# A change to a kernel

A Trainium2 kernel in raw Bass. Each change is traced through the code before it is run; then its result is given, and at the end why.

## The inputs

From the reference program:

~~~python
kernel_name = 'mk_xattn_ffn_d2_seqx_r4_843b65'
~~~

The reference program's inputs, by name, type and shape:

~~~text
x: float32 [2, 512, 256]
ctx_1024: float32 [2, 1024, 256]
fside_Bx16xSxS2_0: float32 [2, 16, 512, 1024]
fside_SxS2_0: float32 [512, 1024]
mask_1x1xSxS2_bk1: bool [1, 1, 512, 1024]
mask_BxS2_bf0: bool [2, 1024]
L0_xattn_Wq: float32 [256, 256]
L0_xattn_bq: float32 [256]
L0_xattn_Wk: float32 [256, 256]
L0_xattn_bk: float32 [256]
L0_xattn_Wv: float32 [256, 256]
L0_xattn_bv: float32 [256]
L0_xattn_Wo: float32 [256, 256]
L0_xattn_bo: float32 [256]
L0_ffn_router_w: float32 [256, 8]
L0_ffn_w0_kernel: float32 [8, 256, 1368]
L0_ffn_w1_kernel: float32 [8, 256, 1368]
L0_ffn_wo_kernel: float32 [8, 1368, 256]
L1_xattn_Wq: float32 [256, 256]
L1_xattn_bq: float32 [256]
L1_xattn_Wk: float32 [256, 256]
L1_xattn_bk: float32 [256]
L1_xattn_Wv: float32 [256, 256]
L1_xattn_bv: float32 [256]
L1_xattn_Wo: float32 [256, 256]
L1_xattn_bo: float32 [256]
L1_ffn_conf_w: float32 [8, 256]
L1_ffn_conf_b: float32 [8]
L1_ffn_gate_w: float32 [8, 1024, 256]
L1_ffn_up_w: float32 [8, 1024, 256]
L1_ffn_down_w: float32 [8, 256, 1024]
L1_ffn_wealth: float32 [8]
~~~

## The kernel

This version passes the check below. Parts that the changes do not touch are left out, as marked.

~~~python
from contextlib import ExitStack, contextmanager
import concourse.bass as bass
from concourse import mybir
F32 = mybir.dt.float32
BF16 = mybir.dt.bfloat16
U8 = mybir.dt.uint8
U32 = mybir.dt.uint32
I32 = mybir.dt.int32
ALU = mybir.AluOpType
ACT = mybir.ActivationFunctionType
AX = mybir.AxisListType
P = 128
B, SQ, SK, D = 2, 512, 1024, 256
NH, DH = 16, 16
TOK = B * SQ
NT = TOK // P
DT = D // P
QT = SQ // P
KT = SK // P
HG = 4
# ... lines 21 to 27 stand in the diff
Q_PARTS = (0, 0, 1, 0, 2, 1)
STACK = 6 * DH
N_DMA = 12
PADROW = STACK
MROW = STACK + 1
ROWS = STACK + 4
AHEAD = 12
NU = NG * B
class Prog:
    def __init__(self, nc, t):
        self.nc, self.t, self.sems = nc, t, []
    def sem(self, name):
        s = self.nc.alloc_semaphore(name=name)
        self.sems.append(s)
        return s
# ... lines 43 to 51 left out
    def sb(self, ctx, name, shape, dt):
        return ctx.enter_context(self.nc.sbuf_tensor(name, shape, dt))
    def banks(self, ctx, name, n):
        return ctx.enter_context(self.nc.psum_tensor(name, [P, n, 512], F32))
class FirstLoads:
    def __init__(self, pr, c):
        self.pr = pr
# ... lines 59 to 64 left out
        self.w_in = [pr.sem(f"wkv_in{l}") for l in range(2)]
        self.ctx_in = [pr.sem(f"ctx_in{i}") for i in range(4)]
        self.id_zero, self.id_done = pr.sem("id_zero"), pr.sem("id_done")
    def tokens(self, sp):
        for i in range(2):
            half = slice(i * NT // 2, (i + 1) * NT // 2)
            sp.dma_start(self.pr.x[:, half], self.pr.t["x"].rearrange("(t p) d -> p t d", p=P)[:, half]
                         ).then_inc(self.x_in[i], 16)
    def context(self, sp):
        t = self.pr.t
        for l in range(2):
            sp.dma_start(self.wk[:, l], t[f"wkT{l}"].rearrange("(t p) n -> p t n", p=P)).then_inc(self.w_in[l], 16)
            sp.dma_start(self.bk[:, l], t[f"bk{l}"]).then_inc(self.w_in[l], 16)
# ... lines 78 to 82 left out
            sp.dma_start(self.wv[:, l], t[f"wvT{l}"].rearrange("(t p) n -> p t n", p=P)).then_inc(self.w_in[l], 16)
            sp.dma_start(self.bv[:, l], t[f"bv{l}"].partition_broadcast(P)).then_inc(self.w_in[l], 16)
    def identities(self, pool):
        pr, nc = self.pr, self.pr.nc
        nc.gpsimd.memset(pr.ident[:], 0.0).then_inc(self.id_zero, 1)
# ... lines 88 to 90 left out
        nc.gpsimd.affine_select(out=pr.ident[:], in_=pr.ident[:], compare_op=ALU.not_equal, fill=1.0,
                                base=0, pattern=[[-1, P]], channel_multiplier=1).then_inc(self.id_done, 1)
        nc.gpsimd.affine_select(out=pr.lower[:], in_=pr.lower[:], compare_op=ALU.is_gt, fill=0.0,
                                base=0, pattern=[[1, P]], channel_multiplier=-1).then_inc(self.id_done, 1)
        pool.wait_ge(self.id_done, 2)
        nc.gpsimd.tensor_copy(pr.ident_bf[:], pr.ident[:]).then_inc(self.id_done, 1)
        for p in range(3):
            blk = slice(32 * p, 32 * p + 32)
            pool.wait_ge(self.id_done, 3 + p)
            nc.gpsimd.tensor_copy(pr.ident3[blk], pr.ident[blk, blk]).then_inc(self.id_done, 1)
        pool.wait_ge(self.id_done, 6)
def passed(eng, step):
    eng.sem_inc(step, 1)
class RowPass:
    def __init__(self, pr, c, l, m, tag):
        self.pr, self.l, self.m = pr, l, m
        self.junk = pr.sb(c, f"junk{tag}", [P, 2, 512], F32)
        self.ps = pr.banks(c, f"s_ps{tag}", 2)
        self.ready, self.done = pr.sem(f"s_ready{tag}"), pr.sem(f"mx_done{tag}")
        self.step = pr.sem(f"row_step{tag}")
    def scores(self, pe, jobs):
        for u, j in jobs:
            i, b = divmod(u, B)
            h, half, qt = j // 8, j % 8 // 4, j % 4
            pe.wait_ge(self.done, u * 32 + j + 1)
            pe.matmul(self.ps[:, j % 2], stack(self.pr.Q[b], MROW, i % 2, h, slice(qt * P, (qt + 1) * P)),
                      stack(self.pr.K[b], MROW, i % 2, h, slice(half * 512, (half + 1) * 512)),
                      start=True, stop=True).then_inc(self.ready, 1)
    def maxima(self, dve, jobs):
        mx = self.m.mx
        for u, j in jobs:
            b = u % B
            h, half, qt = j // 8, j % 8 // 4, j % 4
            dve.wait_ge(self.ready, u * 32 + j + 1)
            first = -4 * BIG
            if half:
                dve.wait_ge(self.done, u * 32 + j + 1 - 4 + 2)
# ... lines 128 to 133 left out
def row_plan(before):
    after = [(u, j) for u in range(1, NU) for j in range(32)]
    plan = {(-1, 0): after[:before]}
    at = before
    for u in range(NU):
        for kt in range(KT):
# ... lines 140 to 143 left out
            at = max(at, n)
# ... lines 145 to 147 left out
def context_products(pr, m, f):
    nc, t = pr.nc, pr.t
    with pr.stage() as c:
        ctxT, wk, wv, bk, bv, w_in, ctx_in = f.ctxT, f.wk, f.wv, f.bk, f.bv, f.w_in, f.ctx_in
        full = pr.sb(c, "k_full", [P, 2, 512], F32)
        rest = pr.sb(c, "k_rest", [P, 2, 512], F32)
        parts = pr.sb(c, "k_parts", [P, 3, DT, B * SK], BF16)
# ... lines 155 to 300 left out
    def __init__(self, pr, c, tag, first=False):
        self.pr, self.tag, self.first = pr, tag, first
# ... lines 303 to 308 left out
        self.s_y, self.s_tr, self.s_yT = (pr.sem(f"{tag}_{x}") for x in ("y", "tr", "yT"))
    def vector(self, dve):
        nc, pr = self.pr.nc, self.pr
# ... lines 312 to 357 left out
def k_stack(pr, sp, l, i, b):
# ... lines 359 to 362 left out
def q_stack(pr, sp, l, i, b):
# ... lines 364 to 370 left out
        for X, rows, value in ((pr.K, slice(STACK, ROWS), 1.0), (pr.Q, slice(STACK, ROWS), 1.0),
                               (pr.K, slice(PADROW, PADROW + 1), 0.0)):
# ... lines 373 to 380 left out
def prepare_attention(pr, l, m, first=None):
    nc, t = pr.nc, pr.t
    with pr.stage() as c:
        norm = NormSteps(pr, c, f"an{l}", first=(l == 0))
# ... lines 385 to 387 left out
        full = pr.sb(c, f"q_full{l}", [P, 2, 512], F32)
        rest = pr.sb(c, f"q_rest{l}", [P, 2, 512], F32)
        parts = m.q_parts
# ... lines 391 to 398 left out
        w_in, m_in = pr.sem(f"wq_in{l}"), pr.sem(f"m_in{l}")
# ... lines 400 to 509 left out
        K, Q, V, load = pr.K, pr.Q, pr.V, pr.load[l]
# ... lines 511 to 522 left out
        pool_step, sp_step = (pr.sem(f"{x}_step{l}") for x in ("pool", "sp"))
# ... lines 524 to 758 left out
def project(pr, c, l, m):
# ... lines 760 to 766 left out
    y_ps = pr.banks(c, f"y_ps{l}", 2)
    o_ready, sum_done, rec_done, o_done = (pr.sem(f"{x}{l}") for x in ("o_ready", "sum_done", "rec_done", "o_done"))
    t_ready, t_done, y_ready, x_done = (pr.sem(f"{x}{l}") for x in ("t_ready", "t_done", "y_ready", "x_done"))
    with nc.Block() as block:
        @block.tensor
        def _(pe):
# ... lines 773 to 779 left out
            def back(i):
# ... lines 781 to 812 left out
        def _(dve):
            def add(i):
# ... lines 815 to 821 left out
            for i in range(NT):
                heads = o_ps[:, i % 3].rearrange("p (h r) -> p h r", h=NH)
# ... lines 824 to 855 left out
def attention_layer(pr, l):
    with pr.stage() as c:
        m = attention_memory(pr, c, l)
        if l == 0:
            with pr.stage() as c0:
                first = FirstLoads(pr, c0)
                m.q_parts = pr.sb(c0, "q_parts0", [P, 3, DT, TOK], BF16)
                prepare_attention(pr, 0, m, first)
                context_products(pr, m, first)
        else:
            m.q_parts = pr.sb(c, "q_parts1", [P, 3, DT, TOK], BF16)
            prepare_attention(pr, 1, m)
        m.out = pr.sb(c, f"o_all{l}", [P, NG, B, SQ], F32)
        attend(pr, l, m)
        project(pr, c, l, m)
def moe_capacity(pr):
    nc, t = pr.nc, pr.t
    HJ = [(j * P, min(P, H0 - j * P)) for j in range((H0 + P - 1) // P)]
    NJ = len(HJ)
    with pr.stage() as c:
# ... lines 876 to 880 left out
        w_in = [pr.sem(f"w_in{s}") for s in range(2)]
        def load_weights(sp, e, s):
            sp.dma_start(w0[s][:], t["w0"][e].rearrange("(t p) h -> p t h", p=P)).then_inc(w_in[s], 16)
            sp.dma_start(w1[s][:], t["w1"][e].rearrange("(t p) h -> p t h", p=P)).then_inc(w_in[s], 16)
            full = (NJ - 1) * P
            sp.dma_start(w2[s][:, 0:NJ - 1], t["w2"][e, 0:full].rearrange("(j p) m -> p j m", p=P)).then_inc(w_in[s], 16)
            sp.dma_start(w2[s][0:H0 - full, NJ - 1], t["w2"][e, full:H0]).then_inc(w_in[s], 16)
        with pr.stage() as c1:
            norm = NormSteps(pr, c1, "fn0")
# ... lines 890 to 895 left out
            spot = [pr.sb(c1, f"spot{k}", [P, NT, CAP], F32) for k in range(2)]
# ... lines 897 to 904 left out
            prod_done, comb_done, disp_done, ct_ready, ct_done, d_ready, d_done = (
                pr.sem(x) for x in ("amount_done", "comb_done", "disp_done", "ct_ready", "ct_done", "d_ready", "d_done"))
            with nc.Block() as block:
# ... lines 908 to 963 left out
                def _(dve):
                    v = nc.vector
                    count = [0]
                    def link(ins):
                        count[0] += 1
                        ins.then_inc(g_step, 1)
                        dve.wait_ge(g_step, count[0])
# ... lines 971 to 1008 left out
                    for g in range(NT + 2):
# ... lines 1010 to 1014 left out
                        if 1 <= g <= NT:
                            dve.wait_ge(prod_done, 2 * g)
                            v.tensor_tensor(comb[:, g - 1], comb[:, g - 1], disp[:, g - 1], ALU.add).then_inc(comb_done, 1)
# ... lines 1018 to 1031 left out
        y_ps = pr.banks(c, "moe_y_ps", 2)
        h_ready, gelu_done, hid_done, e_ready = (pr.sem(x) for x in ("h_ready", "gelu_done", "hid_done", "e_ready"))
        e_copied, ec_in, y_ready, y_done = (pr.sem(x) for x in ("e_copied", "ec_in", "my_ready", "my_done"))
        e_out = [pr.sem("e_out_first"), pr.sem("e_out_last")]
        with nc.Block() as block:
# ... lines 1037 to 1060 left out
            def _(pe):
                with pe.Fori(0, E0 // 2) as i:
                    for s in range(2):
                        e = i * 2 + s
                        pe.wait_ge(w_in[s], i * 64 + 64)
# ... lines 1066 to 1083 left out
                for g in range(NT):
# ... lines 1085 to 1089 left out
                    mm.then_inc(y_ready, 1)
# ... lines 1091 to 1102 left out
            def _(dve):
                nc.vector.memset(eout[:, :, :, 0:1], 0.0).then_inc(e_copied, 2)
                with dve.Fori(0, E0 // 2) as i:
                    for s in range(2):
                        e = i * 2 + s
                        for j, (h0, hn) in enumerate(HJ):
                            dve.wait_ge(gelu_done, e * NJ + j + 1)
                            nc.vector.tensor_tensor(hid[0:hn, j], act_out[0:hn, j % 4], h_ps[0:hn, j % 4, 256:512],
                                                    ALU.mult).then_inc(hid_done, 1)
                        dve.wait_ge(e_ready, e + 1)
                        nc.vector.tensor_copy(eout[:, bass.ds(e, 1)].rearrange("p o r m -> p (o r m)"),
                                              e_ps[:, s]).then_inc(e_copied, 1)
                for g in range(NT):
                    dve.wait_ge(y_ready, g + 1)
                    nc.vector.tensor_tensor(pr.x[:, g], pr.x[:, g], y_ps[:, g % 2, 0:D], ALU.add).then_inc(y_done, 1)
                    dve.wait_ge(y_done, g + 1)
                    nc.vector.bn_stats(pr.stats[:, g], pr.x[:, g])
# ... lines 1120 to 1133 stand in the diff
            sp.dma_start(wd[:, s], t["downT"][e].rearrange("(t p) d -> p t d", p=P)).then_inc(w_in[s], 16)
        with pr.stage() as c1:
            norm = NormSteps(pr, c1, "fn1")
            cw = pr.sb(c1, "conf_w", [P, DT, E1], F32)
            cb = pr.sb(c1, "conf_b", [P, E1], F32)
            wealth = pr.sb(c1, "wealth", [P, E1], F32)
            g3 = lambda name: pr.sb(c1, name, [P, NT, E1], F32)
            g2 = lambda name: pr.sb(c1, name, [P, NT], F32)
            g1 = lambda name: pr.sb(c1, name, [P, E1], F32)
            bids, tmp, chosen, rank, rest = g3("bids"), g3("bid_tmp"), g3("chosen"), g3("rank"), g3("bid_rest")
            both = lambda name: pr.sb(c1, name, [P, 2, NT, E1], F32)
# ... lines 1145 to 1163 stand in the diff
            c_in, y_out, iota_done, l_ready, z_done, sig_done = (
                pr.sem(x) for x in ("c_in", "y_out", "iota_done", "bl_ready", "z_done", "sig_done"))
            b_step, run_done, c_done, r_ready, diff_done, exp_done, hot_done, i_ready = (
                pr.sem(x) for x in ("b_step", "run_done", "c_done", "r_ready", "diff_done", "bexp_done", "hot_done", "i_ready"))
            with nc.Block() as block:
                @block.sync
                def _(sp):
# ... lines 1171 to 1186 stand in the diff
                    norm.pool(pool)
                @block.tensor
                def _(pe):
                    def logits(j):
                        pe.wait_ge(c_in, 48)
                        pe.wait_ge(norm.s_yT, j + 1)
                        for g in (2 * j, 2 * j + 1):
                            for k in range(DT):
                                mm = pe.matmul(rps[:, 0, g * E1:(g + 1) * E1], pr.yT[:, k, g * P:(g + 1) * P], cw[:, k],
                                               start=(k == 0), stop=(k == DT - 1))
                        mm.then_inc(l_ready, 1)
                    norm.tensor(pe, tps, logits)
                    pe.wait_ge(c_done, 1)
                    flat = chosen[:].rearrange("p g e -> p (g e)")
                    pe.matmul(rps[:, 1, 0:NT * E1], pr.lower[:], flat, start=True, stop=True)
# ... lines 1202 to 1215 stand in the diff
                    nc.scalar.activation(low[:], low[:], ACT.Exp).then_inc(exp_done, 1)
                @block.vector
                def _(dve):
                    v = nc.vector
                    n_links = [0]
                    def link(ins):
                        n_links[0] += 1
                        ins.then_inc(b_step, 1)
                        dve.wait_ge(b_step, n_links[0])
                    wide = lambda a: a.unsqueeze(2).broadcast_to([P, NT, E1])
                    by_e = lambda a: a.unsqueeze(1).broadcast_to([P, NT, E1])
                    def best(src, value, one_hot):
# ... lines 1228 to 1234 left out
                    v.tensor_tensor(bids[:], rps[:, 0, 0:NT * E1].rearrange("p (g e) -> p g e", g=NT), by_e(cb[:]),
                                    ALU.add).then_inc(z_done, 1)
# ... lines 1237 to 1244 left out
                    v.tensor_tensor(chosen[:], one[:, 0], one[:, 1], ALU.add).then_inc(c_done, 1)
                    v.tensor_tensor(low[:], top[1][:], top[0][:], ALU.subtract).then_inc(diff_done, 1)
# ... lines 1247 to 1249 left out
                    link(v.tensor_tensor(share[1][:], low[:], share[0][:], ALU.mult))
                    dve.wait_ge(r_ready, 1)
                    flat = lambda bank: rps[:, bank, 0:NT * E1].rearrange("p (g e) -> p g e", g=NT)
                    link(v.tensor_copy(total[:], flat(2)))
                    src = total
                    for i, step in enumerate((1, 2, 4)):
                        dst = run[i % 2]
                        v.tensor_copy(dst[:, 0:step], src[:, 0:step]).then_inc(run_done, 1)
                        v.tensor_tensor(dst[:, step:], src[:, step:], src[:, 0:NT - step], ALU.add).then_inc(run_done, 1)
                        dve.wait_ge(run_done, 2 * i + 2)
                        src = dst
# ... lines 1261 to 1480 stand in the diff
        pr.x = pr.sb(ctx, "x_tok", [P, NT, D], F32)
        pr.y = pr.sb(ctx, "y_tok", [P, NT, D], F32)
        pr.stats = pr.sb(ctx, "x_stats", [P, NT, 6], F32)
        pr.yT = pr.sb(ctx, "y_T", [P, DT, TOK], F32)
# ... lines 1485 to 1501 stand in the diff
    a = {k: np.asarray(x) for k, x in v.items()}
    T = lambda x: np.ascontiguousarray(np.swapaxes(x, -1, -2))
    flag = lambda x: np.ascontiguousarray(x).view(np.uint32)
    t = {
        "x": a["x"].reshape(TOK, D),
        "ctxT": T(a["ctx_1024"].reshape(B * SK, D)),
        "mask": flag(a["mask_1x1xSxS2_bk1"].reshape(SQ, SK)),
        "maskT": flag(T(a["mask_1x1xSxS2_bk1"].reshape(SQ, SK))),
# ... lines 1510 to 1524 left out
            t[f"b{n}{l}"] = a[f"L{l}_xattn_b{n}"]
    return {k: np.ascontiguousarray(x) for k, x in t.items()}
SCRATCH = {
    "k_scr": ([2, 3, D, B * SK], BF16),
    "q_scr": ([2, 3, D, TOK], BF16),
# ... lines 1530 to 1536 stand in the diff
    import concourse.bacc as bacc
    from concourse.bass_utils import run_bass_kernel_spmd
    nc = bacc.Bacc("TRN2", target_bir_lowering=False, num_devices=1)
    arrays = laid_out(inputs)
    t = {k: nc.dram_tensor(f"in_{k}", a.shape, mybir.dt.from_np(a.dtype), kind="ExternalInput").ap()
         for k, a in arrays.items()}
    t["out"] = nc.dram_tensor("out", [TOK, D], F32, kind="ExternalOutput").ap()
# ... lines 1544 to 1548 left out
~~~

## The check

Each version is built for the chip and then run in the instruction-level simulator with its race detector on. The run must end, and the outputs must be finite and agree with the reference within bounds. A version can fail by a data race, a semaphore race, a deadlock, NaN or inf, wrong values, a read of memory that it has not written, or a refusal by the build. The simulator fills memory that was never written with NaN and refuses most reads of bytes that still belong to an earlier tile.

## Change 1, to the kernel above

~~~diff
--- before.py
+++ after.py
@@ -21,7 +21,11 @@
 NG = NH // HG
 E0, H0, CAP = 8, 1368, 32
 E1, I1 = 8, 1024
-TILES = 2 * TOK // P + E1 - 1
+PART = 128
+QUADS = P // PART
+STEPS = (2 * TOK // PART + E1 - 1 + QUADS - 1) // QUADS
+PARTS = STEPS * QUADS
+NS = 4
 BIG = float(2.0 ** 100)
 EPS = 1e-5
 K_PARTS = (0, 1, 0, 2, 0, 1)
@@ -1120,14 +1124,14 @@
 def moe_top2(pr):
     nc, t = pr.nc, pr.t
     with pr.stage() as c:
-        wg = pr.sb(c, "wg", [P, 2, DT, I1], F32)
-        wu = pr.sb(c, "wu", [P, 2, DT, I1], F32)
-        wd = pr.sb(c, "wd", [P, 2, I1 // P, D], F32)
-        rows = pr.sb(c, "row_token", [P, TILES], U32)
-        slots = pr.sb(c, "token_row", [P, 2, NT], U32)
+        wg = pr.sb(c, "wg", [P, NS, DT, I1], F32)
+        wu = pr.sb(c, "wu", [P, NS, DT, I1], F32)
+        wd = pr.sb(c, "wd", [P, NS, I1 // P, D], F32)
+        rows = pr.sb(c, "row_token", [P, STEPS], U32)
+        dest = pr.sb(c, "row_dest", [P, STEPS], U32)
         share = [pr.sb(c, f"share{k}", [P, NT], F32) for k in range(2)]
-        table = pr.sb(c, "tile_table", [P, 2 * TILES + E1], I32)
-        w_in = [pr.sem(f"w1_in{s}") for s in range(2)]
+        table = pr.sb(c, "part_table", [P, PARTS + STEPS + E1], I32)
+        w_in = [pr.sem(f"w1_in{s}") for s in range(NS)]
         def load_weights(sp, e, s):
             sp.dma_start(wg[:, s], t["gateT"][e].rearrange("(t p) i -> p t i", p=P)).then_inc(w_in[s], 16)
             sp.dma_start(wu[:, s], t["upT"][e].rearrange("(t p) i -> p t i", p=P)).then_inc(w_in[s], 16)
@@ -1145,19 +1149,25 @@
             one, pick = both("one_hot"), both("pick")
             top, low = [g2("bid0"), g2("bid1")], g2("bid_low")
             k2 = lambda name: pr.sb(c1, name, [P, 2, NT], F32)
-            place, full, tile_no, slot_f, spot = (k2(x) for x in ("place_in", "full_tiles", "tile_no", "slot_f", "spot_in"))
+            full, slot_f, spot = (k2(x) for x in ("full_steps", "slot_f", "spot_in"))
             total, run = g3("tile_total"), [g3("run0"), g3("run1")]
-            tiles, start = g1("tiles"), g1("start")
+            parts, start, last = g1("parts"), g1("start"), g1("last_step")
             ends = [g1("end0"), g1("end1"), g1("end2")]
             high, low_t = g2("token_high"), g2("token_low")
-            steps = pr.sb(c1, "steps", [P, 8], F32)
-            big = pr.sb(c1, "compare", [P, TILES, 8], F32)
+            part_line = pr.sb(c1, "part_line", [P, TOK // PART], F32)
+            quad_line = pr.sb(c1, "quad_line", [P, STEPS], F32)
+            step_line = pr.sb(c1, "step_line", [P, STEPS], F32)
+            fills = pr.sb(c1, "fills", [P, E1, TOK // PART], F32)
+            spans = pr.sb(c1, "spans", [P, E1, STEPS], F32)
+            past = pr.sb(c1, "past", [P, PARTS, 7], F32)
+            over = pr.sb(c1, "over", [P, 2, NT, STEPS - 1], F32)
             line = pr.sb(c1, "line", [P, P], F32)
-            expert = pr.sb(c1, "expert_of", [P, TILES], F32)
-            odd = pr.sb(c1, "odd", [P, TILES], F32)
+            expert = pr.sb(c1, "expert_of", [P, PARTS], F32)
+            wrap = pr.sb(c1, "wrap", [P, PARTS], F32)
+            token_f = pr.sb(c1, "token_f", [P, 2, STEPS], F32)
             hot_row = pr.sb(c1, "hot_row", [P, 2 * NT, P], BF16)
-            hot_tile = pr.sb(c1, "hot_tile", [P, 2 * NT, TILES], F32)
-            hot_token = pr.sb(c1, "hot_token", [P, 2 * NT, 2, TILES], BF16)
+            hot_step = pr.sb(c1, "hot_step", [P, 2 * NT, STEPS], F32)
+            hot_token = pr.sb(c1, "hot_token", [P, 2 * NT, 3, STEPS], BF16)
             tps = pr.banks(c1, "gtr_ps", 2)
             rps = pr.banks(c1, "bid_ps", 3)
             ips = pr.banks(c1, "row_ps", 1)
@@ -1171,16 +1181,19 @@
                     sp.dma_start(cw[:], t["confT"].rearrange("(t p) e -> p t e", p=P)).then_inc(c_in, 16)
                     sp.dma_start(cb[:], t["conf_b"].partition_broadcast(P)).then_inc(c_in, 16)
                     sp.dma_start(wealth[:], t["wealth"].partition_broadcast(P)).then_inc(c_in, 16)
-                    load_weights(sp, 0, 0)
-                    load_weights(sp, 1, 1)
-                    sp.wait_ge(norm.s_y, NT)
-                    sp.dma_start(t["y_scr"].rearrange("(t p) d -> p t d", p=P), pr.y[:]).then_inc(y_out, 16)
+                    for e in range(NS):
+                        load_weights(sp, e, e)
                     sp.wait_ge(y_out, 16)
                 @block.gpsimd
                 def _(pool):
                     g = nc.gpsimd
                     loose = dict(allow_small_or_imprecise_dtypes=True)
-                    g.iota(steps[:], pattern=[[P, 8]], base=0, channel_multiplier=0, **loose).then_inc(iota_done, 1)
+                    g.iota(part_line[:], pattern=[[PART, TOK // PART]], base=0, channel_multiplier=0,
+                           **loose).then_inc(iota_done, 1)
+                    g.iota(quad_line[:], pattern=[[QUADS, STEPS]], base=0, channel_multiplier=0,
+                           **loose).then_inc(iota_done, 1)
+                    g.iota(step_line[:], pattern=[[P, STEPS]], base=0, channel_multiplier=0,
+                           **loose).then_inc(iota_done, 1)
                     g.iota(line[:], pattern=[[1, P]], base=0, channel_multiplier=0, **loose).then_inc(iota_done, 1)
                     g.iota(high[:], pattern=[[1, NT]], base=0, channel_multiplier=0, **loose).then_inc(iota_done, 1)
                     g.iota(low_t[:], pattern=[[0, NT]], base=0, channel_multiplier=1, **loose).then_inc(iota_done, 1)
@@ -1202,14 +1215,16 @@
                     pe.matmul(rps[:, 2, 0:NT * E1], pr.ones[:], flat, start=True, stop=True).then_inc(r_ready, 1)
                     for n in range(2 * NT):
                         if n % NT == 0:
-                            pe.wait_ge(hot_done, 3 * (n // NT + 1))
-                        mm = pe.matmul(ips[:, 0, 0:2 * TILES], hot_row[:, n],
+                            pe.wait_ge(hot_done, 4 * (n // NT + 1))
+                        mm = pe.matmul(ips[:, 0, 0:3 * STEPS], hot_row[:, n],
                                        hot_token[:, n].rearrange("p o t -> p (o t)"),
                                        start=(n == 0), stop=(n == 2 * NT - 1))
                     mm.then_inc(i_ready, 1)
                 @block.scalar
                 def _(act):
                     norm.scalar(act, tps)
+                    act.wait_ge(norm.s_y, NT)
+                    act.dma_start(t["y_scr"].rearrange("(t p) d -> p t d", p=P), pr.y[:]).then_inc(y_out, 16)
                     act.wait_ge(z_done, 1)
                     nc.scalar.activation(bids[:], bids[:], ACT.Sigmoid).then_inc(sig_done, 1)
                     act.wait_ge(diff_done, 1)
@@ -1261,220 +1276,230 @@
                     count = src[:, NT - 1]
                     link(v.tensor_tensor(rank[:], flat(1), src[:], ALU.add))
                     link(v.tensor_tensor(rank[:], rank[:], total[:], ALU.subtract))
-                    dve.wait_ge(iota_done, 4)
-                    grid = big[:, 0:E1]
-                    link(v.tensor_tensor(grid, count.unsqueeze(2).broadcast_to([P, E1, 8]),
-                                         steps[:].unsqueeze(1).broadcast_to([P, E1, 8]), ALU.is_gt))
-                    link(v.tensor_reduce(tiles[:], grid, AX.X, ALU.add))
-                    link(v.tensor_scalar(tiles[:], tiles[:], 1.0, None, ALU.max))
-                    src = tiles
+                    dve.wait_ge(iota_done, 6)
+                    link(v.tensor_tensor(fills[:], count.unsqueeze(2).broadcast_to([P, E1, TOK // PART]),
+                                         part_line[:].unsqueeze(1).broadcast_to([P, E1, TOK // PART]), ALU.is_gt))
+                    link(v.tensor_reduce(parts[:], fills[:], AX.X, ALU.add))
+                    link(v.tensor_scalar(parts[:], parts[:], 1.0, None, ALU.max))
+                    src = parts
                     for i, step in enumerate((1, 2, 4)):
                         end = ends[i]
                         v.tensor_copy(end[:, 0:step], src[:, 0:step]).then_inc(run_done, 1)
                         v.tensor_tensor(end[:, step:], src[:, step:], src[:, 0:E1 - step], ALU.add).then_inc(run_done, 1)
                         dve.wait_ge(run_done, 2 * i + 8)
                         src = end
-                    link(v.tensor_tensor(start[:], end[:], tiles[:], ALU.subtract))
-                    link(v.tensor_tensor(big[:, :, 0:7], end[:, 0:7].unsqueeze(1).broadcast_to([P, TILES, 7]),
-                                         line[:, 0:TILES].unsqueeze(2).broadcast_to([P, TILES, 7]), ALU.is_le))
-                    link(v.tensor_reduce(expert[:], big[:, :, 0:7], AX.X, ALU.add))
-                    link(v.tensor_tensor(big[:, :, 0:4], expert[:].unsqueeze(2).broadcast_to([P, TILES, 4]),
-                                         line[:, 1:8:2].unsqueeze(1).broadcast_to([P, TILES, 4]), ALU.is_equal))
-                    link(v.tensor_reduce(odd[:], big[:, :, 0:4], AX.X, ALU.add))
-                    link(v.tensor_copy(table[:, 0:TILES], odd[:]))
-                    link(v.tensor_scalar(table[:, TILES:2 * TILES], expert[:], 1.0, None, ALU.add))
-                    link(v.tensor_scalar(table[:, 2 * TILES:], end[:], 1.0, None, ALU.add))
-                    twice = lambda a: a.unsqueeze(1).broadcast_to([P, 2, NT, E1])
-                    link(v.tensor_tensor(pick[:], one[:], twice(rank[:]), ALU.mult))
-                    link(v.tensor_reduce(place[:], pick[:], AX.X, ALU.add))
-                    link(v.tensor_tensor(pick[:, :, :, 0:7], place[:].unsqueeze(3).broadcast_to([P, 2, NT, 7]),
-                                         steps[:, 1:8].unsqueeze(1).unsqueeze(1).broadcast_to([P, 2, NT, 7]), ALU.is_ge))
-                    link(v.tensor_reduce(full[:], pick[:, :, :, 0:7], AX.X, ALU.add))
-                    link(v.tensor_tensor(pick[:], one[:], start[:].unsqueeze(1).unsqueeze(1).broadcast_to([P, 2, NT, E1]),
-                                         ALU.mult))
-                    link(v.tensor_reduce(tile_no[:], pick[:], AX.X, ALU.add))
-                    link(v.scalar_tensor_tensor(out=slot_f[:], in0=tile_no[:], scalar=float(P), in1=place[:],
+                    link(v.tensor_tensor(start[:], end[:], parts[:], ALU.subtract))
+                    link(v.scalar_tensor_tensor(out=rank[:], in0=by_e(start[:]), scalar=float(PART), in1=rank[:],
                                                 op0=ALU.mult, op1=ALU.add))
-                    v.tensor_scalar(slots[:], slot_f[:], float(P), None, ALU.add)
-                    link(v.tensor_tensor(tile_no[:], tile_no[:], full[:], ALU.add))
-                    link(v.scalar_tensor_tensor(out=spot[:], in0=full[:], scalar=-float(P), in1=place[:],
+                    link(v.tensor_tensor(pick[:], one[:], rank[:].unsqueeze(1).broadcast_to([P, 2, NT, E1]), ALU.mult))
+                    link(v.tensor_reduce(slot_f[:], pick[:], AX.X, ALU.add))
+                    link(v.tensor_tensor(over[:], slot_f[:].unsqueeze(3).broadcast_to([P, 2, NT, STEPS - 1]),
+                                         step_line[:, 1:].unsqueeze(1).unsqueeze(1)
+                                         .broadcast_to([P, 2, NT, STEPS - 1]), ALU.is_ge))
+                    link(v.tensor_reduce(full[:], over[:], AX.X, ALU.add))
+                    link(v.scalar_tensor_tensor(out=spot[:], in0=full[:], scalar=-float(P), in1=slot_f[:],
                                                 op0=ALU.mult, op1=ALU.add))
                     for k in range(2):
                         mine = slice(k * NT, (k + 1) * NT)
-                        link(v.tensor_tensor(hot_tile[:, mine], tile_no[:, k].unsqueeze(2).broadcast_to([P, NT, TILES]),
-                                             line[:, 0:TILES].unsqueeze(1).broadcast_to([P, NT, TILES]), ALU.is_equal))
+                        link(v.tensor_tensor(hot_step[:, mine], full[:, k].unsqueeze(2).broadcast_to([P, NT, STEPS]),
+                                             line[:, 0:STEPS].unsqueeze(1).broadcast_to([P, NT, STEPS]), ALU.is_equal))
                         for o, x in enumerate((high, low_t)):
-                            v.tensor_tensor(hot_token[:, mine, o], hot_tile[:, mine],
-                                            x[:].unsqueeze(2).broadcast_to([P, NT, TILES]), ALU.mult).then_inc(hot_done, 1)
+                            v.tensor_tensor(hot_token[:, mine, o], hot_step[:, mine],
+                                            x[:].unsqueeze(2).broadcast_to([P, NT, STEPS]), ALU.mult).then_inc(hot_done, 1)
+                        v.tensor_scalar(hot_token[:, mine, 2], hot_step[:, mine], float(k + 1), None,
+                                        ALU.mult).then_inc(hot_done, 1)
                         v.tensor_tensor(hot_row[:, mine], spot[:, k].unsqueeze(2).broadcast_to([P, NT, P]),
                                         line[:].unsqueeze(1).broadcast_to([P, NT, P]), ALU.is_equal).then_inc(hot_done, 1)
+                    link(v.tensor_tensor(past[:], end[:, 0:7].unsqueeze(1).broadcast_to([P, PARTS, 7]),
+                                         line[:, 0:PARTS].unsqueeze(2).broadcast_to([P, PARTS, 7]), ALU.is_le))
+                    link(v.tensor_reduce(expert[:], past[:], AX.X, ALU.add))
+                    link(v.tensor_scalar(wrap[:], expert[:], float(NS), -float(NS), ALU.is_ge, ALU.mult))
+                    link(v.tensor_tensor(table[:, 0:PARTS], wrap[:], expert[:], ALU.add))
+                    link(v.tensor_scalar(table[:, PARTS:PARTS + STEPS], expert[:, QUADS - 1::QUADS], 1.0, None, ALU.add))
+                    link(v.tensor_tensor(spans[:], end[:].unsqueeze(2).broadcast_to([P, E1, STEPS]),
+                                         quad_line[:].unsqueeze(1).broadcast_to([P, E1, STEPS]), ALU.is_gt))
+                    link(v.tensor_reduce(last[:], spans[:], AX.X, ALU.add))
+                    link(v.tensor_copy(table[:, PARTS + STEPS:], last[:]))
                     dve.wait_ge(i_ready, 1)
-                    link(v.tensor_copy(odd[:], ips[:, 0, TILES:2 * TILES]))
-                    link(v.scalar_tensor_tensor(out=rows[:], in0=ips[:, 0, 0:TILES], scalar=float(P), in1=odd[:],
-                                                op0=ALU.mult, op1=ALU.add))
-        now = pr.sb(c, "rows_now", [P, 2], U32)
+                    link(v.tensor_copy(token_f[:, 0], ips[:, 0, STEPS:2 * STEPS]))
+                    link(v.scalar_tensor_tensor(out=token_f[:, 1], in0=ips[:, 0, 0:STEPS], scalar=float(P),
+                                                in1=token_f[:, 0], op0=ALU.mult, op1=ALU.add))
+                    link(v.tensor_copy(rows[:], token_f[:, 1]))
+                    link(v.scalar_tensor_tensor(out=dest[:], in0=ips[:, 0, 2 * STEPS:3 * STEPS], scalar=float(TOK),
+                                                in1=token_f[:, 1], op0=ALU.mult, op1=ALU.add))
         xg = pr.sb(c, "xg", [P, 2, D], F32)
-        xgT = pr.sb(c, "xg_T", [P, DT, P], F32)
+        xgT = pr.sb(c, "xg_T", [P, 2, DT, P], F32)
         silu = pr.sb(c, "silu", [P, 2, 512], F32)
         prod = pr.sb(c, "silu_up", [P, 2, 512], F32)
         prodT = pr.sb(c, "silu_up_T", [P, 8, P], F32)
-        y_all = pr.sb(c, "y_all", [P, TILES + 1, D], F32)
-        back = pr.sb(c, "y_back", [P, NT, 2, D], F32)
+        y_row = pr.sb(c, "y_rows", [P, 2, D], F32)
+        back = pr.sb(c, "y_back", [P, 2, NT, D], F32)
         gu_ps = pr.banks(c, "gu_ps", 4)
         tr_ps = pr.banks(c, "pt_ps", 2)
         xt_ps = pr.banks(c, "xt_ps", 1)
         y_ps = pr.banks(c, "y2_ps", 1)
         xg_in = [pr.sem(f"xg_in{s}") for s in range(2)]
-        ready, pool_step, now_done, xt_ready, xT_done = (
-            pr.sem(x) for x in ("weights_ready", "pool_step", "now_done", "xt_ready", "xT_done"))
-        g_ready, u_ready, silu_done, prod_done, tr_ready = (
-            pr.sem(x) for x in ("g_ready", "u_ready", "silu_done", "prod_done", "tr_ready"))
-        pT_done = [pr.sem("pT_done0"), pr.sem("pT_done1")]
-        y_ready, y_copied, y_sent, x_done = (pr.sem(x) for x in ("y2_ready", "y2_copied", "y2_sent", "x2_done"))
-        x_out, back_in = pr.sem("x_out"), [pr.sem(f"back_in{g}") for g in range(NT)]
-        def tiles_of(eng, tile):
-            with eng.Fori(0, TILES // 2) as i:
-                for s in range(2):
-                    tile(i * 2 + s, i, s, True)
-            tile(TILES - 1, TILES // 2, 0, False)
+        y_sent = [pr.sem(f"y_sent{s}") for s in range(2)]
+        ready, xt_ready, xT_done = (pr.sem(x) for x in ("weights_ready", "xt_ready", "xT_done"))
+        g_ready, u_ready, silu_done, prod_done = (pr.sem(x) for x in ("g_ready", "u_ready", "silu_done", "prod_done"))
+        tr_ready, pT_done = [pr.sem(f"tr_ready{h}") for h in range(2)], [pr.sem(f"pT_done{h}") for h in range(2)]
+        y_ready, y_copied, x_done, x_out = (pr.sem(x) for x in ("y2_ready", "y2_copied", "x2_done", "x_out"))
+        back_in = [pr.sem(f"back_in{n}") for n in range(4)]
+        HT = NT // 2
+        def all_sent(eng):
+            eng.wait_ge(y_sent[0], 16 * (STEPS - STEPS // 2))
+            eng.wait_ge(y_sent[1], 16 * (STEPS // 2))
+        def results_back(eng, k, half):
+            eng.dma_start(back[:, k, half * HT:(half + 1) * HT],
+                          t["contrib"][(k + 1) * TOK + half * HT * P:(k + 1) * TOK + (half + 1) * HT * P]
+                          .rearrange("(t p) d -> p t d", p=P)).then_inc(back_in[2 * k + half], 16)
         with nc.Block() as block:
             @block.sync
             def _(sp):
-                def arrived(n, s):
-                    sp.wait_ge(w_in[s], n * 48 + 48)
+                def arrived(e):
+                    sp.wait_ge(w_in[e % NS], e // NS * 48 + 48)
                     sp.sem_inc(ready, 1)
-                arrived(0, 0)
-                arrived(0, 1)
-                with sp.Fori(1, E1 // 2) as i:
-                    for s in range(2):
-                        last = sp.value_load(table[0:1, bass.ds(i * 2 + s - 2 + 2 * TILES, 1)], min_val=1, max_val=TILES + 1)
-                        sp.wait_ge(y_ready, last)
-                        load_weights(sp, i * 2 + s, s)
-                        arrived(i, s)
+                for e in range(NS):
+                    arrived(e)
+                for e in range(NS, E1):
+                    at = PARTS + STEPS + e - NS
+                    last_step = sp.value_load(table[0:1, at:at + 1], min_val=1, max_val=STEPS)
+                    sp.wait_ge(y_ready, last_step)
+                    load_weights(sp, e, e % NS)
+                    if e > NS:
+                        arrived(e - 1)
+                arrived(E1 - 1)
+                all_sent(sp)
+                for half in range(2):
+                    results_back(sp, 0, half)
                 for g in range(NT):
-                    sp.wait_ge(x_done, 2 * g + 2)
+                    sp.wait_ge(x_done, NT + g + 1)
                     sp.dma_start(t["out"][g * P:(g + 1) * P], pr.x[:, g]).then_inc(x_out, 16)
                 sp.wait_ge(x_out, 16 * NT)
             @block.gpsimd
             def _(pool):
-                def fetch(T, s):
-                    pool.wait_ge(xt_ready, T + 1)
-                    pool.sem_inc(pool_step, 1)
-                    nc.gpsimd.tensor_copy(now[:, s:s + 1], rows[:, bass.ds(T, 1)]).then_inc(now_done, 1)
-                    pool.wait_ge(now_done, T + 1)
-                    pool.sem_inc(pool_step, 1)
-                    pool.indirect_dma_start(out=xg[:, s], out_offset=None, in_=t["y_scr"],
-                                            in_offset=bass.IndirectOffsetOnAxis(ap=now[:, s:s + 1], axis=0),
-                                            bounds_check=TOK - 1).then_inc(xg_in[s], 16)
-                tiles_of(pool, lambda T, i, s, has_next: fetch(T, s))
-                pool.wait_ge(y_sent, 16 * (TILES + 1))
-                for g in range(NT):
-                    for k in range(2):
-                        pool.indirect_dma_start(out=back[:, g, k], out_offset=None, in_=t["row_scr"],
-                                                in_offset=bass.IndirectOffsetOnAxis(ap=slots[:, k, g:g + 1], axis=0),
-                                                bounds_check=(TILES + 1) * P - 1).then_inc(back_in[g], 16)
+                def fetch(T):
+                    if T >= 2:
+                        pool.wait_ge(xt_ready, T - 1)
+                    pool.indirect_dma_start(out=xg[:, T % 2], out_offset=None, in_=t["y_scr"],
+                                            in_offset=bass.IndirectOffsetOnAxis(ap=rows[:, T:T + 1], axis=0),
+                                            bounds_check=TOK - 1).then_inc(xg_in[T % 2], 16)
+                def deliver(T):
+                    pool.wait_ge(y_copied, T + 1)
+                    pool.indirect_dma_start(out=t["contrib"],
+                                            out_offset=bass.IndirectOffsetOnAxis(ap=dest[:, T:T + 1], axis=0),
+                                            in_=y_row[:, T % 2], in_offset=None,
+                                            bounds_check=3 * TOK - 1).then_inc(y_sent[T % 2], 16)
+                fetch(0)
+                fetch(1)
+                for T in range(STEPS):
+                    if T + 2 < STEPS:
+                        fetch(T + 2)
+                    deliver(T)
             @block.tensor
             def _(pe):
-                pe.sem_inc(xt_ready, 2)
-                pe.sem_inc(y_ready, 1)
-                def turn_x(T, i, s):
-                    pe.wait_ge(xg_in[s], i * 16 + 16)
+                slot_reg = [[pe.alloc_register(f"weight_slot{s}{q}") for q in range(QUADS)] for s in range(2)]
+                def turn_x(T):
+                    pe.wait_ge(xg_in[T % 2], T // 2 * 16 + 16)
                     for k in range(DT):
-                        mm = pe.transpose(xt_ps[:, 0, k * P:(k + 1) * P], xg[:, s, k * P:(k + 1) * P], pr.ident[:])
+                        mm = pe.transpose(xt_ps[:, 0, k * P:(k + 1) * P], xg[:, T % 2, k * P:(k + 1) * P], pr.ident[:])
                     mm.then_inc(xt_ready, 1)
-                def up(w, slot, bank, h, done):
+                def slots_of(T):
+                    return [pe.snap(r, min_val=0, max_val=NS - 1) for r in slot_reg[T % 2]]
+                def up(T, w, slots, bank, h, done):
                     for k in range(DT):
-                        mm = pe.matmul(gu_ps[:, bank], xgT[:, k], w[:, bass.ds(slot, 1), k, h * 512:(h + 1) * 512],
-                                       start=(k == 0), stop=(k == DT - 1))
+                        for q in range(QUADS):
+                            rq = slice(q * PART, (q + 1) * PART)
+                            mm = pe.matmul(gu_ps[rq, bank], xgT[:, T % 2, k, rq],
+                                           w[:, bass.ds(slots[q], 1), k, h * 512:(h + 1) * 512],
+                                           start=(k == 0), stop=(k == DT - 1))
                     mm.then_inc(done, 1)
                 def turn_prod(T, h):
-                    pe.wait_ge(prod_done, T * 2 + h + 3)
+                    pe.wait_ge(prod_done, 2 * T + h + 1)
                     for j in range(4):
                         mm = pe.transpose(tr_ps[:, h, j * P:(j + 1) * P], prod[:, h, j * P:(j + 1) * P], pr.ident[:])
-                    mm.then_inc(tr_ready, 1)
-                def down(T, slot, h):
+                    mm.then_inc(tr_ready[h], 1)
+                def down(T, slots, h):
                     pe.wait_ge(pT_done[h], T + 1)
-                    if h == 0:
-                        pe.wait_ge(y_copied, T + 1)
+                    if h == 0 and T:
+                        pe.wait_ge(y_copied, T)
                     for j in range(4 * h, 4 * h + 4):
-                        mm = pe.matmul(y_ps[:, 0, 0:D], prodT[:, j], wd[:, bass.ds(slot, 1), j],
-                                       start=(j == 0), stop=(j == 7))
+                        for q in range(QUADS):
+                            rq = slice(q * PART, (q + 1) * PART)
+                            mm = pe.matmul(y_ps[rq, 0, 0:D], prodT[:, j, rq], wd[:, bass.ds(slots[q], 1), j],
+                                           start=(j == 0), stop=(j == 7))
                     if h == 1:
                         mm.then_inc(y_ready, 1)
-                slot_reg = [pe.alloc_register(f"weight_slot{s}") for s in range(2)]
-                def start(T, s):
-                    pe.reg_load(slot_reg[s], table[0:1, bass.ds(T, 1)])
-                    need = pe.value_load(table[0:1, bass.ds(T + TILES, 1)], min_val=1, max_val=E1)
+                def begin(T):
+                    for q in range(QUADS):
+                        pe.reg_load(slot_reg[T % 2][q], table[0:1, T * QUADS + q:T * QUADS + q + 1])
+                    need = pe.value_load(table[0:1, PARTS + T:PARTS + T + 1], min_val=1, max_val=E1)
                     pe.wait_ge(ready, need)
                     pe.wait_ge(xT_done, T + 1)
-                    pe.wait_ge(prod_done, T * 2 + 1)
-                    up(wg, slot_of(s), 0, 0, g_ready)
-                def slot_of(s):
-                    return pe.snap(slot_reg[s], min_val=0, max_val=1)
-                def tile(T, i, s, has_next):
-                    slot = slot_of(s)
-                    up(wu, slot, 1, 0, u_ready)
-                    pe.wait_ge(prod_done, T * 2 + 2)
-                    up(wg, slot, 2, 1, g_ready)
+                    if T:
+                        pe.wait_ge(prod_done, 2 * T - 1)
+                    slots = slots_of(T)
+                    up(T, wg, slots, 0, 0, g_ready)
+                    return slots
+                turn_x(0)
+                slots = begin(0)
+                for T in range(STEPS):
+                    up(T, wu, slots, 1, 0, u_ready)
+                    if T:
+                        pe.wait_ge(prod_done, 2 * T)
+                    up(T, wg, slots, 2, 1, g_ready)
                     turn_prod(T, 0)
-                    up(wu, slot, 3, 1, u_ready)
-                    if has_next:
-                        turn_x(T + 1, i + s, 1 - s)
-                    down(T, slot, 0)
+                    if T + 1 < STEPS:
+                        turn_x(T + 1)
+                    up(T, wu, slots, 3, 1, u_ready)
+                    down(T, slots, 0)
                     turn_prod(T, 1)
-                    if has_next:
-                        start(T + 1, 1 - s)
-                    down(T, slot, 1)
-                turn_x(0, 0, 0)
-                start(0, 0)
-                tiles_of(pe, tile)
+                    after = begin(T + 1) if T + 1 < STEPS else None
+                    down(T, slots, 1)
+                    slots = after
             @block.scalar
             def _(act):
-                def send(n):
-                    act.wait_ge(y_copied, n + 1)
-                    act.dma_start(t["row_scr"][bass.ds(n * P, P)], y_all[:, bass.ds(n, 1)]
-                                  .rearrange("p o d -> p (o d)")).then_inc(y_sent, 16)
-                def tile(T, i, s, has_next):
+                for T in range(STEPS):
                     for h in range(2):
                         act.wait_ge(g_ready, T * 2 + h + 1)
                         nc.scalar.activation(silu[:, h], gu_ps[:, 2 * h], ACT.Silu).then_inc(silu_done, 1)
-                        if h == 0:
-                            send(T)
-                tiles_of(act, tile)
-                send(TILES)
+                all_sent(act)
+                for half in range(2):
+                    results_back(act, 1, half)
             @block.vector
             def _(dve):
                 def turn_x_out(T):
-                    dve.wait_ge(xt_ready, T + 3)
-                    nc.vector.tensor_copy(xgT[:], xt_ps[:, 0, 0:D].rearrange("p (k n) -> p k n", k=DT)).then_inc(xT_done, 1)
+                    dve.wait_ge(xt_ready, T + 1)
+                    nc.vector.tensor_copy(xgT[:, T % 2], xt_ps[:, 0, 0:D].rearrange("p (k n) -> p k n", k=DT)
+                                          ).then_inc(xT_done, 1)
                 def multiply(T, h):
                     dve.wait_ge(silu_done, T * 2 + h + 1)
                     dve.wait_ge(u_ready, T * 2 + h + 1)
                     nc.vector.tensor_tensor(prod[:, h], silu[:, h], gu_ps[:, 2 * h + 1], ALU.mult).then_inc(prod_done, 1)
-                def tile(T, i, s, has_next):
+                def turn_prod_out(T, h):
+                    dve.wait_ge(tr_ready[h], T + 1)
+                    nc.vector.tensor_copy(prodT[:, 4 * h:4 * h + 4],
+                                          tr_ps[:, h].rearrange("p (j n) -> p j n", j=4)).then_inc(pT_done[h], 1)
+                turn_x_out(0)
+                for T in range(STEPS):
                     multiply(T, 0)
                     turn_prod_out(T, 0)
+                    if T + 1 < STEPS:
+                        turn_x_out(T + 1)
                     multiply(T, 1)
-                    if has_next:
-                        turn_x_out(T + 1)
                     turn_prod_out(T, 1)
-                    dve.wait_ge(y_ready, T + 2)
-                    nc.vector.tensor_copy(y_all[:, bass.ds(T + 1, 1)].rearrange("p o d -> p (o d)"),
-                                          y_ps[:, 0, 0:D]).then_inc(y_copied, 1)
-                def turn_prod_out(T, h):
-                    dve.wait_ge(tr_ready, T * 2 + h + 1)
-                    nc.vector.tensor_copy(prodT[:, 4 * h:4 * h + 4],
-                                          tr_ps[:, h].rearrange("p (j n) -> p j n", j=4)).then_inc(pT_done[h], 1)
-                nc.vector.memset(y_all[:, 0], 0.0).then_inc(y_copied, 1)
-                nc.vector.memset(prod[:, :, 0:1], 0.0).then_inc(prod_done, 2)
-                turn_x_out(0)
-                tiles_of(dve, tile)
-                for g in range(NT):
-                    dve.wait_ge(back_in[g], 32)
-                    for k in range(2):
-                        nc.vector.scalar_tensor_tensor(out=pr.x[:, g], in0=back[:, g, k], scalar=share[k][:, g:g + 1],
+                    dve.wait_ge(y_ready, T + 1)
+                    if T >= 2:
+                        dve.wait_ge(y_sent[T % 2], T // 2 * 16)
+                    nc.vector.tensor_copy(y_row[:, T % 2], y_ps[:, 0, 0:D]).then_inc(y_copied, 1)
+                for k in range(2):
+                    for g in range(NT):
+                        if g % HT == 0:
+                            dve.wait_ge(back_in[2 * k + g // HT], 16)
+                        if k:
+                            dve.wait_ge(x_done, g + 1)
+                        nc.vector.scalar_tensor_tensor(out=pr.x[:, g], in0=back[:, k, g], scalar=share[k][:, g:g + 1],
                                                        in1=pr.x[:, g], op0=ALU.mult, op1=ALU.add).then_inc(x_done, 1)
-                        dve.wait_ge(x_done, 2 * g + k + 1)
 def main_program(nc, t):
     with ExitStack() as ctx:
         pr = Prog(nc, t)
@@ -1485,17 +1510,18 @@
         pr.ident = pr.sb(ctx, "ident", [P, P], F32)
         pr.ident_bf = pr.sb(ctx, "ident_bf", [P, P], BF16)
         pr.ident3 = pr.sb(ctx, "ident3", [3 * 32, 32], BF16)
-        pr.K = [pr.sb(ctx, f"k_stack{b}", [P, 2, HG, SK], BF16) for b in range(B)]
-        pr.Q = [pr.sb(ctx, f"q_stack{b}", [P, 2, HG, SQ], BF16) for b in range(B)]
         pr.load = [[pr.sem(f"kq_in{l}{b}") for b in range(B)] for l in range(2)]
-        pr.V = [pr.sb(ctx, f"v_unit{b}", [P, KT, HG, 32], F32) for b in range(B)]
         pr.lower = pr.sb(ctx, "lower", [P, P], F32)
         pr.ones = pr.sb(ctx, "ones", [P, P], F32)
         pr.desc = pr.sb(ctx, "desc", [P, 8], F32)
         pr.place = pr.sb(ctx, "place", [P, CAP], F32)
-        attention_layer(pr, 0)
-        moe_capacity(pr)
-        attention_layer(pr, 1)
+        with ExitStack() as heads:
+            pr.K = [pr.sb(heads, f"k_stack{b}", [P, 2, HG, SK], BF16) for b in range(B)]
+            pr.Q = [pr.sb(heads, f"q_stack{b}", [P, 2, HG, SQ], BF16) for b in range(B)]
+            pr.V = [pr.sb(heads, f"v_unit{b}", [P, KT, HG, 32], F32) for b in range(B)]
+            attention_layer(pr, 0)
+            moe_capacity(pr)
+            attention_layer(pr, 1)
         moe_top2(pr)
 def laid_out(v):
     import numpy as np
@@ -1530,7 +1556,7 @@
     "mask_scr": ([3, P, KT, SQ], BF16),
     "v_scr": ([P, B * KT, D], F32),
     "y_scr": ([TOK, D], F32),
-    "row_scr": ([(TILES + 1) * P, D], F32),
+    "contrib": ([3 * TOK, D], F32),
     "e_scr": ([E0, NT * CAP, D], F32),
 }
 def kernel(**inputs):
~~~

### Trace

1. The diff, in order.
- Constants: `PART = 128`, so `QUADS` = 1, `STEPS` = 16+7 = 23, `PARTS` = 23, `NS` = 4.
- Weights `wg`/`wu`/`wd` get 4 slots; `dest` replaces `slots`; `table` holds 23+23+8 = 54 words; `w_in` has 4 semaphores.
- First block: new grids (`fills`, `spans`, `past`, `over`), `token_f`, and a third plane in `hot_token`. Six iotas replace four. The `y_scr` store moves from SP to the scalar queue. `hot_done` counts 4 per k.
- Second block: loops are unrolled. `xgT` is doubled, `y_row` has two slots, and results scatter into `contrib`. `tr_ready`, `pT_done` and `y_sent` are split; the priming increments and memsets go.
- `main_program`: K, Q and V live in `heads`, closed before `moe_top2`. `row_scr` becomes `contrib` with 3072 rows.

2. Space. The three weight tensors take 32 KiB each, 48 KiB more than before. The `heads` scope frees K 32, Q 16 and V 8, which is 56 KiB, and `y_all` (24 tiles of 1 KiB) goes. `back` stays at 16 KiB, and the new grids are about 1 KiB each. `heads` is entered last and closed first, so stack order holds. PSUM in the second block is 4+2+1+1 = 8 banks. It fits.

3. Routing arithmetic. `fills` compares a count with 0,128,...,896; a count of 300 gives 3 parts, and `ALU.max` keeps at least one. The prefix waits are `2 * i + 8` = 8, 10, 12, after six earlier increments. Then `rank` becomes start·128 + rank in place, element on element. `over` counts the thresholds 128..2816 (22 of them) at or below the slot, giving slot // 128; `spot` is the remainder. Slot 300 gives step 2, row 44. `dve.wait_ge(iota_done, 6)` matches the six iotas. All dependent operations go through `link`.

4. One-hot matmul. Does the PE read `hot_token` early? Per k the increments are two from high/low, one from the k+1 plane and one from `hot_row`: 4, then 8, the values in `4 * (n // NT + 1)`. The right operand is 3·23 = 69 bf16 columns, values at most 127, exact in bf16; the output is 69 fp32 in one bank. `start` is set only at n=0. DVE waits on `i_ready`, then builds `rows` = high·128+low and `dest` = choice·1024+token. Each of these takes at most one PSUM input. An unfilled slot gets `rows` = 0 and `dest` = 0, both in bounds.

5. Table. `past` has seven comparisons, so an expert is at most 7, unused tail steps included. `wrap` is −4 from expert 4 on, so slots stay in 0..3. `last` counts 0..22 below `end`, which is `end` itself, 1..23. The readers use offsets T, 23+T and 46+e−4, the regions that were written.

6. The `y_scr` store. The scalar queue now runs `act.wait_ge(norm.s_y, NT)` after `norm.scalar`. SP still ends with `sp.wait_ge(y_out, 16)` before the block closes, so the gather in the next block follows the landed store. The body of `norm` is left out; the wait value is the one SP used.

7. Weight ring. SP loads e=4 after `y_ready >= last_step` for expert 0. The last down matmul of that step raises `y_ready`, and matmuls finish in order, so slot 0 has no reader left. `w_in[0]` goes 48 then 96, with load 4 issued after `arrived(0)`. Can `arrived(e-1)`, placed after load(e), hang? It needs the end of expert e−4. Each expert has at least one step, so that end is at least two steps before expert e−1 starts. `begin(T+1)` runs with T results already signalled, so SP gets through. `arrived(E1 - 1)` brings `ready` to 8.

8. PE and DVE, T=0. `turn_x(0)` makes `xt_ready` 1, `turn_x_out(0)` makes `xT_done` 1, and `begin(0)` needs exactly 1. `up` for banks 0 and 1 follows, then bank 2. `multiply(0,0)` makes `prod_done` 1, which `turn_prod(0,0)` wants. `turn_x(1)` precedes `turn_x_out(1)`. `down(0,0)` waits `pT_done[0]` 1 with no `y_copied` wait. `multiply(0,1)` makes `prod_done` 2, and `turn_prod(0,1)` wants 2. The dropped offsets (the memsets' +2 and +1) are dropped in every wait.

9. T=11. `begin(11)` waits `prod_done` 21, which is `multiply(10,0)`, freeing banks 0 and 1; the product itself waited for silu. Value 22 frees banks 2 and 3. `tr_ps[h]` is freed by `pT_done[h]` 11, waited in `down(10,h)`. `prodT` is overwritten after DVE has passed `y_ready` 11. `xgT[12 % 2]` was last read in step 10, covered by the same wait. `xt_ps` is rewritten after `xT_done` 12, met in `begin(11)`. `y_ps` waits `y_copied` 11.

10. T=22. `turn_x` and `begin` are skipped, and `after` is None. `fetch` stops at 22. `fetch(22)` waits `xt_ready` 21, so `xg[0]` has been consumed by `turn_x(20)`.

11. Pool cycle? `fetch(T+2)` needs `turn_x(T)`, which needs only `fetch(T)`; `deliver(T)` then needs `y_copied` T+1. DVE's copy at T needs `y_sent[T % 2] >= T // 2 * 16`: T=2 wants 16, from `deliver(0)`. T and T+2 never share a semaphore in flight. This chain closes without a loop.

12. Read-back. `all_sent` wants 16·12 = 192 and 16·11 = 176, the full totals. Each token has one slot per choice, so rows 1024..3071 are all written once. `back_in` reaches 16 per half. `x_done` serialises the two additions into `pr.x[:, g]`; SP stores after NT+g+1.

13. Do two scatters touch the same bytes? Unfilled slots all carry `dest` 0. There are 2944 slots for 2048 rows, so any step with an unfilled slot writes contrib row 0, and neighbouring tail steps both do. `deliver(T+1)` waits only `y_copied`, which implies completion of T−1, not T. The Trainium skill's DMA page states that DMAs on one queue are not ordered in their writes, and that a repeated index in one scatter leaves one writer's data. So row 0 has unordered writers. No line reads rows 0..1023: both `results_back` calls begin at (k+1)·TOK. The result cannot depend on the winner. Whether this write-write overlap of indirect targets is counted stays open.

14. Registers. `slot_reg` alternates by T%2, and `snap` is taken after the load, so `begin(T+1)` does not disturb the slot used by `down(T, slots, 1)`. `need` is used at once.

15. Weighing. Counters, banks, ring slots and arithmetic all close. The one exposed place is the shared dump row in step 13, which would be a data race if counted. The riskiest read is `results_back`, closed by `all_sent`. The whole has matching waits for every removed one; the forecast is a pass, with a data race on `contrib` row 0 as the main alternative.

Verdict before the run: it passes the check (chance of passing: 63 in 100).

### Result

The version failed with a data race.

~~~text
RaceCondition: Single-core race (core 0)
WRITE(contrib) without proper synchronization with prior op WRITE(contrib) that updates y_sent0 to 64, but this WRITE only waited on y_sent0 >= 48 since its last clear or decrement (313 increments before that are not counted). Both are SDMA packets (numbered per (queue, engine) ring, over the whole run, in the order their producers registered them): prior is packets on SWDGE queue 0 (qPoolDynamic) engines 8,9,10,11,12,13,14,15 (#15 on engine 0); current is packets on SWDGE queue 0 (qPoolDynamic) engines 0,1,2,3,4,5,6,7,8,9,10,11,12,13,14,15 (#17 on engine 0): the two DMAs spray these bytes ove [cut]
Prior Instruction I-10552 :  PL DMACopy out=[dt.float32@contrib_set:[[256, 3072], [1, 256]]] in=[dt.float32@y_rows_set:[[512, 128], [1, 256]], dt.uint32@row_dest_set+6:[[23, 128], [1, 1]], R[Pool_val_3071_10550]] queue=qPoolDynamic mode=Copy oob_is_err=True cce_op=AluOpType.bypass single_packet=False ant_dge_precooked=False  update:S[y_sent0]+=16
Current Instruction I-10560 :  PL DMACopy out=[dt.float32@contrib_set:[[256, 3072], [1, 256]]] in=[dt.float32@y_rows_set+256:[[512, 128], [1, 256]], dt.uint32@row_dest_set+7:[[23, 128], [1, 1]], R[Pool_val_3071_10558]] queue=qPoolDynamic mode=Copy oob_is_err=True cce_op=AluOpType.bypass single_packet=False ant_dge_precooked=False  update:S[y_sent1]+=16
~~~

## Trying a fix

Step 13 found it: `row_dest_set+6` and `+7` are T=6 and T=7, likely sharing unfilled-slot row 0. T=6 raises `y_sent0` to 64; T=7 inherits only 48, T=4's total. `deliver(T)` needs the previous scatter's full count.

~~~diff
--- before.py
+++ after.py
@@ -1387,4 +1387,6 @@
                 def deliver(T):
                     pool.wait_ge(y_copied, T + 1)
+                    if T:
+                        pool.wait_ge(y_sent[(T - 1) % 2], (T + 1) // 2 * 16)
                     pool.indirect_dma_start(out=t["contrib"],
                                             out_offset=bass.IndirectOffsetOnAxis(ap=dest[:, T:T + 1], axis=0),
~~~

At T=7 the wait is `y_sent[0]` at 64, T=6's full total; at T=1 it is 16. Only earlier scatters feed these counts, so no cycle opens, and the next increment of that semaphore follows the wait. No space is added. Repeated row 0 inside one scatter remains, though nothing reads it. The main risk is that this repetition, or a fault after step 7 of the loop, was hidden. Chance of passing: 85 in 100.

The patched version passed the check.

The pass bears out the missing wait between neighbouring scatters; the patched version was not run on a chip. The patch cures the fault and keeps the rest of the change, but gives up the overlap of neighbouring scatters, also where a pair shares no row. Giving unfilled slots in neighbouring steps different rows below 1024, where `dest` is built, would be another place. That row 0 is the shared one stays likely, since no run printed the indices.

## Why change 1 failed

The deciding rule is on the Trainium skill's DMA page: DMAs on one queue are not ordered in their writes, and waiting for the completion semaphore's full count orders them. Before the change the stores went to `t["row_scr"][bass.ds(n * P, P)]`, different rows for each tile, so they needed no order among themselves.

On a chip (not run) the result is unharmed: both `results_back` reads start at `(k + 1) * TOK`, so row 0 is never read. The repair makes the writes ordered without changing any value used.

The trace in hindsight. Step 13 reached the pair and the missing order: "`deliver(T+1)` waits only `y_copied`, which implies completion of T−1, not T". It then left open whether the overlap is counted, and step 15 forecast a pass with the race as the main alternative. That was the error. The check printed with the kernel fails a version for a data race, and no reader of the bytes is required. Step 13's own count, 2944 slots for 2048 rows, together with the zero `dest`, made overlapping writes with nothing between them likely, so the forecast should have been a data race.

Step 15's "Counters, banks, ring slots and arithmetic all close" holds for the values waited on, but the forecast set the stated criterion aside. Step 2's "about 1 KiB each" is rough: `fills` is 256 bytes and `over` 1408; the conclusion stands. Step 1 lists `pT_done` among the semaphores that are split, but the removed lines already held it as a list of two; of the three only `tr_ready` and `y_sent` were split. Step 3's "All dependent operations go through `link`" is too broad: the prefix sums are ordered by `run_done`, whose waits the same step counts. Step 11's "which needs only `fetch(T)`" is also too strong: PE reaches `turn_x(T)` for T above 0 only after `turn_prod(T - 1, 0)` and its wait on `prod_done`. Those products need no Pool instruction after `fetch(T+2)`, so its conclusion stands.

To carry over. When indirect scatters send their unused rows to one dump row, check that each scatter is ordered after every earlier scatter that may write that row, for example by its full completion count, waited for directly or through another engine, or give scatters that may overlap different dump rows. Alternating semaphores that only protect the source slots leave neighbouring writes unordered, and the race check objects even if the dump row is never read.
